# A change to a kernel

A Trainium2 kernel in raw Bass. Each change is traced through the code before it is run; then its result is given, and at the end why.

## The inputs

From the reference program:

~~~python
kernel_name = 'mk_gnn_preln_d4_gnn_r8_22ed6f'
~~~

The reference program's inputs, by name, type and shape:

~~~text
x: float32 [6250, 64]
src: int32 [200000]
dst: int32 [200000]
edge_attr_16: float32 [200000, 16]
edge_attr_8: float32 [200000, 8]
edge_weight: float32 [200000]
L0_gnn_W: float32 [3, 64, 64]
L0_gnn_b: float32 [3, 64]
L1_gnn_W1: float32 [64, 80]
L1_gnn_W2: float32 [64, 64]
L1_gnn_att_l: float32 [64]
L1_gnn_att_r: float32 [64]
L1_gnn_bias: float32 [64]
L1_gnn_ln_gamma: float32 [64]
L1_gnn_ln_beta: float32 [64]
L2_gnn_W1: float32 [136, 64]
L2_gnn_b1: float32 [64]
L2_gnn_W2: float32 [64, 64]
L2_gnn_b2: float32 [64]
L3_gnn_W: float32 [64, 64]
L3_gnn_attn_l: float32 [64]
L3_gnn_attn_r: float32 [64]
L3_gnn_bias: float32 [64]
~~~

## The kernel

This version passes the check below. Parts that the changes do not touch are left out, as marked.

~~~python
import math
from contextlib import ExitStack
import numpy as np
import concourse.bass as bass
from concourse import mybir
F32 = mybir.dt.float32
I32 = mybir.dt.int32
BF16 = mybir.dt.bfloat16
ALU = mybir.AluOpType
ACT = mybir.ActivationFunctionType
AX = mybir.AxisListType
P = 128
N_NODES = 6250
N_EDGES = 200000
D = 64
LAYERS = 3
D16, D8 = 16, 8
T = -(-N_NODES // P)
TP = -(-T // 4) * 4
# ... lines 20 to 23 left out
BODY = 16
LAG = 8
CA = 4
BODY_A = 8
NGR = KC // 2
NCH = NGR // BODY
# ... lines 30 to 33 left out
SCHED = 7
# ... lines 35 to 38 left out
ROW = D + 1
NGA = KC // CA
NA = -(-(-(-N_EDGES // (CA * P)) + T - 1) // BODY_A) * BODY_A
ITER_A = NA // BODY_A
RING_A = 8
PEELED_A = 9
RING = 4
COLS = RING * 2 * BODY
ITER = NG // BODY
# ... lines 48 to 57 stand in the diff
NO_SCORE = -2.0 ** 60
BIG = 2.0 ** 100
START = 2.0 ** 90
# ... lines 61 to 70 left out
C_ID, C_TRI, C_IOTA, C_ONE, C_BIN, C_GRP = 0, P, 2 * P, 3 * P, 4 * P, 4 * P + NB
# ... lines 72 to 74 left out
C_ROW = C_MID + NB
# ... lines 76 to 79 left out
def need(eng, sem, value):
    if isinstance(value, int) and value <= 0:
        return
    eng.wait_ge(sem, value)
class Own:
    def __init__(self, eng, sem):
        self.eng, self.sem, self.n = eng, sem, 0
    def wait(self):
        need(self.eng, self.sem, self.n)
    def count(self, instruction):
        instruction.then_inc(self.sem, 1)
        self.n = self.n + 1
def build(nc, d, out):
    with ExitStack() as ctx:
        def sb(name, shape, dt=F32):
            return ctx.enter_context(nc.sbuf_tensor(name, shape, dt))
        def sem(name):
            return ctx.enter_context(nc.semaphore(name))
        X = sb("X", [P, TP, D])
        MASK_END = CA * NA
        EB_END = MASK_END + BODY * 2 * D8
        G_START = max(EB_END, 7 * KC - COLS * ROW)
        UZ_START = G_START + COLS * ROW
# ... lines 103 to 109 left out
        G = area[:, G_START:UZ_START].rearrange("p (s c) -> p s c", c=ROW)
# ... lines 111 to 115 left out
        small = {n: sb("n_" + n, [P, TP]) for n in
# ... lines 117 to 153 left out
        quads = sb("quads", [1, P * SCHED // 4], I32)
        const = sb("const", [P, C_ALL])
        ident, tri = const[:, C_ID:C_ID + P], const[:, C_TRI:C_TRI + P]
# ... lines 157 to 161 left out
        own_row = const[:, C_ROW:C_ROW + 1]
# ... lines 163 to 180 left out
        ve = sb("ve", [P, D16])
        HB = sb("HB", [P, LAYERS, D])
# ... lines 183 to 189 stand in the diff
        OHB = sb("OHB", [P, 8, 2, P], BF16)
# ... lines 191 to 197 stand in the diff
        V_A = V[:, :, :, :].rearrange("p r s c -> p (r s c)").rearrange("p (r s c) -> p r s c", r=2, s=CA)
        RES = sb("RES", [P, LAG + NA + BODY_A])
        RESw = sb("RESw", [P, BODY_A + LAG])
        DLw = sb("DLw", [P, 2 * BODY])
        u_, w_, arg_ = (sb("e_" + n, [P, 8, CA]) for n in ("u", "w", "arg"))
# ... lines 203 to 216 left out
        chosen = sb("chosen", [P, ON_CHIP])
        code = OHB[:, :, :, :].rearrange("p q s c -> p (q s c)")[:, 0:ON_CHIP * P]
# ... lines 219 to 241 left out
        bank = [ctx.enter_context(nc.psum_tensor(f"bank{i}", [P, 512], F32)) for i in range(8)]
        ps_x = [bank[0], bank[1]]
        ps_m = [bank[2], bank[7]]
        ps_e = [bank[3], bank[4]]
# ... lines 246 to 252 stand in the diff
        e8_items = nc.dram_tensor("e8_items", (P, NG * 2 * D8), F32).ap()
        packed_rows = packed.rearrange("p s c -> (p s) c")
        packed_groups = packed.rearrange("p (g s) c -> p g s c", s=2)
        packed_groups_a = packed.rearrange("p (g s) c -> p g s c", s=CA)
# ... lines 257 to 262 left out
        cleared, quads_made = sem("cleared"), sem("quads_made")
        e8_out = [sem("e8_out0"), sem("e8_out1")]
        e8_in, group_in, src_made, rows_here = sem("e8_in"), sem("group_in"), sem("src_made"), sem("rows_here")
# ... lines 266 to 278 left out
        ut_ready, y_ready, y_copied = sem("ut_ready"), sem("y_ready"), sem("y_copied")
        table_made, table_stored = sem("table_made"), sem("table_stored")
        idx_ready = [sem("idx_ready0"), sem("idx_ready1")]
        gathered = [[sem(f"gathered{h}_{q}") for q in range(BODY)] for h in (0, 1, 2)]
        taken_e, squared_e, tile_made_e, tile_ready_e = sem("taken_e"), sem("squared_e"), sem("tile_made_e"), sem("tile_ready_e")
        chosen_ready_e, code_spread_e, code_ready_e = sem("chosen_ready_e"), sem("code_spread_e"), sem("code_ready_e")
        tile_used_e = sem("tile_used_e")
        go = sem("go")
# ... lines 287 to 292 stand in the diff
        zr_ready, agg_ready, acc_done = sem("zr_ready"), sem("agg_ready"), sem("acc_done")
        oht_ready, pre_ready, r_ready = sem("oht_ready"), sem("pre_ready"), sem("r_ready")
# ... lines 295 to 301 stand in the diff
        def n_items(n):
            return NA if PLAN[n][0] == ATT else NG
        ITEMS_BEFORE = [sum(n_items(m) for m in range(n)) for n in range(PASSES)]
        ROWS_BEFORE = [sum(NGA if PLAN[m][0] == ATT else NGR for m in range(n)) for n in range(PASSES + 1)]
        SHARED = {3: 0, 4: NA, 5: NA + NG}
        WINDOWS = {3: 0, 4: 2 * ITER_A + 1, 5: 2 * ITER_A + 1 + ITER}
        def fetched(n):
            return BODY - {GCN: ON_CHIP, MLP: ON_CHIP_E, ATT: 0}[PLAN[n][0]] // 2
# ... lines 310 to 315 stand in the diff
            if on_chip:
                with nc.Fori(1, NCH, engines=[eng.engine], hint_back_edge=True) as i:
                    body(None, i, True)
            with nc.Fori(NCH if on_chip else 1, ITER, engines=[eng.engine], hint_back_edge=True) as i:
# ... lines 320 to 342 left out
        def values(eng, what, n, top):
# ... lines 344 to 346 left out
            return [eng.snap(r, donate=True, min_val=0, max_val=top) for r in regs]
        def items_of(eng, i, back, top):
            return values(eng, sched[0:1, ds(i * BODY + (LAG - back), BODY + back)], BODY + back, top)
# ... lines 350 to 357 stand in the diff
        @block.sync
        def _(sp):
            sp.dma_start(const[:, :], d["constants"]).then_inc(s_const, 16)
            sp.dma_start(dst_raw, d["dst"]).then_inc(s_dst, 16)
# ... lines 362 to 377 left out
            sp.wait_ge(cleared, 1)
            for to, what in small_loads:
                sp.dma_start(to, what).then_inc(s_w, 16)
            sp.dma_start(gid, d["group_ids"]).then_inc(s_gid, 16)
            sp.dma_start(X[:, 0:T, :], d["x"]).then_inc(s_x, 16)
            sp.wait_ge(sched_made, 2)
            sp.dma_start(sched_d.rearrange("(p j) -> p j", p=P), sched_i[:, :]).then_inc(sched_stored, 16)
            sp.wait_ge(sched_stored, 16)
            sp.dma_start(sched[0:1, LAG:LAG + P * SCHED], sched_d.rearrange("(a n) -> a n", a=1)).then_inc(sched_loaded, 16)
            sp.dma_start(sched_ad.rearrange("(p j) -> p j", p=P), sched_ai[:, :]).then_inc(sched_stored, 16)
            sp.wait_ge(sched_stored, 32)
            sp.dma_start(sched_a[0:1, LAG:LAG + P * SCHED_A], sched_ad.rearrange("(a n) -> a n", a=1)).then_inc(sched_loaded, 16)
            sp.wait_ge(pos_made, 1)
            for h in range(2):
                sp.dma_start(slab[:, h, :, :], d["payload"][:, h * SLAB:(h + 1) * SLAB, :]).then_inc(slab_in[h], 16)
                sp.dma_start(slab_pos[:, h, :], pos[:, h * SLAB:(h + 1) * SLAB]).then_inc(slab_in[h], 16)
            for j in range(len(PLACED)):
                sp.wait_ge(pos_made, j + 1)
                with sp.Fori(max(sum(PLACED[:j]), 1), sum(PLACED[:j + 1])) as i:
                    for h in range(2):
                        sp.wait_ge(scattered[h], i * (16 * SLAB))
                        at = i * (2 * SLAB) + h * SLAB
                        sp.dma_start(slab[:, h, :, :], d["payload"][:, bass.ds(at, SLAB), :]).then_inc(slab_in[h], 16)
                        sp.dma_start(slab_pos[:, h, :], pos[:, bass.ds(at, SLAB)]).then_inc(slab_in[h], 16)
            for n in range(PASSES):
                sp.wait_ge(table_made, n + 1)
                sp.dma_start(table.rearrange("(p t) c -> p (t c)", p=P),
                             (Y if n else ACC)[:, :, :].rearrange("p t c -> p (t c)")).then_inc(table_stored, 16)
                def indices(i, h):
                    if n == 0:
                        sp.wait_ge(src_made, i + 1)
                    sp.dma_start(idx[:, h, :], SRC[:, ds(i * (2 * BODY) + BODY * h, BODY)]).then_inc(idx_ready[h], 16)
                def rows_of(i, last):
# ... lines 411 to 421 stand in the diff
                        else:
                            sp.wait_ge(taken_e, i + 1)
                        sp.sem_inc(rows_here, 1)
# ... lines 425 to 429 left out
            sp.wait_ge(out_made, 1)
            full = N_NODES // P
            sp.dma_start(out[0:full * P, :].rearrange("(t p) c -> p t c", p=P), X[:, 0:full, :]).then_inc(out_stored, 16)
            sp.dma_start(out[full * P:N_NODES, :], X[0:N_NODES - full * P, full, :]).then_inc(out_stored, 16)
            sp.wait_ge(out_stored, 32)
        @block.gpsimd
        def _(pool):
            with pool.Fori(0, KC // (2 * SLAB)) as i:
                for h in range(2):
                    pool.wait_ge(slab_in[h], i * 32 + 32)
                    pool.sem_inc(go, 1)
# ... lines 441 to 444 left out
            for n, (kind, kb) in enumerate(PLAN):
# ... lines 446 to 448 left out
                def gathers(i, slot):
                    for h in range(2):
                        pool.wait_ge(idx_ready[h], i * 16 + 16 * (n * NCH + 1))
                        for q in range(BODY // 2 * h, min(BODY // 2 * (h + 1), fetched(n))):
                            if kind != ATT:
                                need(pool, used, i * (BODY * each) + ((before_n + q - BODY + 1) * each - late))
# ... lines 455 to 461 stand in the diff
                                    in_offset=bass.IndirectOffsetOnAxis(ap=idx[:, h, j:j + 1], axis=0),
                                ).then_inc(gathered[LANDS[n]][q], 16)
                if kind == ATT:
# ... lines 465 to 471 left out
                with pool.Fori(0, NCH // RING) as i:
                    for k in range(RING):
                        gathers(i * RING + (k + 1), (k + 1) % RING)
# ... lines 475 to 480 stand in the diff
                instruction.then_inc(fn_arg, 1)
                asked[0] += 1
                v.wait_ge(fn_res, asked[0])
            def nodes(tile):
                return tile[:, :]
# ... lines 486 to 505 left out
            def move(to, a):
                return v.tensor_scalar(to, a, 1.0, None, ALU.mult)
# ... lines 508 to 614 left out
            first, items_a = RES[:, LAG:LAG + NA], gid[:, 0:NA]
# ... lines 616 to 685 left out
            def product_starts():
                own.wait()
                v.tensor_copy(small["res"][:, 0:1], small["r"][:, 0:1]).then_inc(mm_src, 1)
            def each_step(evict):
# ... lines 690 to 692 left out
                for i in range(STEPS_N):
                    v.wait_ge(y_ready, STEPS_N * m + i + 1)
                    width = {3: D + 2, 4: 2 * D, 5: D, 6: D + 2}[m]
                    got = ps_ty[i % 2][:, 0:4 * width].rearrange("p (t c) -> p t c", t=4)
                    evict(slice(4 * i, 4 * i + 4), got).then_inc(y_copied, 1)
# ... lines 698 to 703 left out
                own.wait()
                v.wait_ge(y_copied, STEPS_N * mm_asked[0])
# ... lines 706 to 712 stand in the diff
                gb = ITEMS_BEFORE[n]
                eb = SHARED.get(n)
                def weighted_one_hot(g, u, i, q, quad):
# ... lines 716 to 726 left out
                def attributes(g, u, r):
                    need(v, mt_ready, g + (eb - 7))
                    move(E8S[:, r, :], e8_flat[:, u, :]).then_inc(el_ready, 1)
                def choose(i, made=None):
# ... lines 731 to 734 left out
                    move(chosen[:, :], SRC[:, ds(at, ON_CHIP)]).then_inc(chosen_ready, 1)
                def tile_hots(i, u):
# ... lines 737 to 752 stand in the diff
                    need(v, code_spread_e, i)
                    at = i * (2 * BODY) + (2 * BODY - ON_CHIP_E)
                    move(chosen_e, SRC[:, ds(at, ON_CHIP_E)]).then_inc(chosen_ready_e, 1)
# ... lines 756 to 762 left out
                def take_rows_e(i):
                    v.wait_ge(tile_used_e, i * T + T)
                    need(v, h_done, i * (3 * BODY) + 3 * kb)
                    got = ps_rows_e[:, 0:6 * D].rearrange("p (s k c) -> p s c k", s=2, k=3)
                    q = BODY - 1
                    v.tensor_reduce(G[:, on_chip_col(i, q), 0:D], got, AX.X, ALU.add).then_inc(taken_e, 1)
                def hidden(g, r, col):
# ... lines 770 to 772 left out
                    v.tensor_tensor(H[:, r, :, :], ps_e[r % 2][:, 0:2 * D].rearrange("p (s c) -> p s c", s=2),
                                    G_groups[:, bass.ds(col, 1), :, 0:D].rearrange("p a s c -> p (a s) c"), ALU.add).then_inc(h_done, 1)
# ... lines 775 to 780 left out
                    v.scalar_tensor_tensor(H[:, r, :, :], H[:, r, :, :], 0.0, RB[:, r, :, 0, 0:D],
                                           ALU.max, ALU.subtract).then_inc(h_done, 1)
                    yield
                def rest(g, r):
# ... lines 785 to 801 left out
                def step(u, i, t, cols, quad, on_chip):
                    def live(back):
                        return not isinstance(i, int) or 0 <= BODY * i + u - back < NG
# ... lines 805 to 807 left out
                    if kind == MLP:
                        first = hidden(g - 4, (u - 4) % 4, cols[u - 4 + LAG]) if live(4) else iter(())
# ... lines 810 to 828 left out
                    if on_chip:
                        tile_hots(i, u)
                    if live(0):
# ... lines 832 to 838 stand in the diff
                def split_attributes(i):
                    need(v, el_ready, i * BODY + eb)
# ... lines 841 to 843 left out
                    first, second, last = E8P[:, :, 0:6:2, :], E8P[:, :, 1:6:2, :], E8P[:, :, 6:8, :]
                    e0 = i * 4 + 1
                    v.tensor_copy(first, raw.unsqueeze(2).to_broadcast(three)).then_inc(split_done, 1)
                    v.wait_ge(split_done, e0)
                    v.tensor_tensor(e8_rest[:, :, :], raw, E8P[:, :, 0, :], ALU.subtract).then_inc(split_done, 1)
                    v.wait_ge(split_done, e0 + 1)
                    v.tensor_copy(second, e8_rest[:, :, :].unsqueeze(2).to_broadcast(three)).then_inc(split_done, 1)
                    v.wait_ge(split_done, e0 + 2)
                    v.tensor_tensor(last, e8_rest[:, :, :].unsqueeze(2).to_broadcast([P, BODY, 2, 2 * D8]),
                                    E8P[:, :, 1, :].unsqueeze(2).to_broadcast([P, BODY, 2, 2 * D8]),
                                    ALU.subtract).then_inc(split_done, 1)
                    v.wait_ge(split_done, e0 + 3)
                def windows(i):
                    if kind == GCN:
                        return
                    last = isinstance(i, int) and i == ITER
                    need(v, oh_ready, i * BODY + gb)
                    if not last:
                        if kind == MLP:
                            split_attributes(i)
                        move(DLw[:, :], DL[:, bass.ds(i * (2 * BODY), 2 * BODY)]).then_inc(win_done, 1)
                    v.wait_ge(win_done, i + (WINDOWS[n] + (0 if last else 1)))
# ... lines 866 to 933 left out
            def att_pass(n):
                kb, gb, eb = PLAN[n][1], ITEMS_BEFORE[n], SHARED[n]
                slope = SLOPES[n]
                sr = small_ring
                own_score = EAV if n == 3 else MASK
                def own_scores(g, u, r, words):
                    need(v, v_ready, g * 2 + (2 * kb - 14))
                    if u % 4 == 0:
                        v.wait_ge(rows_here, (words[u + 3 + LAG] & 511) + (ROWS_BEFORE[n] + 1))
                    scores = GA_groups[:, bass.ds(words[u + LAG] & 63, 1), :, D].rearrange("p a s -> p (a s)")
                    v.tensor_tensor(EL[:, r, :], scores, own_score[:, ds(g * CA, CA)], ALU.add).then_inc(el_ready, 1)
# ... lines 945 to 949 left out
                def largest(g, r):
                    v.wait_ge(x_ready, g + (kb + 1))
                    need(v, dm_done, g + (kb - 7))
# ... lines 953 to 988 stand in the diff
                    got = GA_groups[:, bass.ds(slot, 1), :, 0:D].rearrange("p a s c -> p (a s) c")
                    v.tensor_tensor(ZR_A[:, r % 2, :, 0:D], got,
                                    ZR_A[:, r % 2, :, D].unsqueeze(2).to_broadcast([P, CA, D]), ALU.mult).then_inc(zr_ready, 1)
# ... lines 992 to 998 left out
                def windows(i):
                    last = isinstance(i, int) and i == ITER_A
# ... lines 1001 to 1007 stand in the diff
                    def live(back):
# ... lines 1009 to 1014 stand in the diff
                    if live(4):
                        weigh(g - 4, (u - 4) % 8, words[u - 4 + LAG] & 63)
                    if live(2):
# ... lines 1018 to 1020 left out
                    if live(2):
                        bound(g - 2, (u - 2) % 8)
                    next(edges, None)
# ... lines 1024 to 1033 stand in the diff
                            windows(i)
                            body.words = values(v, sched_a[0:1, ds(i * BODY_A, BODY_A + LAG)], BODY_A + LAG, T * 512 + 511)
                        step(u, i, body.words)
# ... lines 1037 to 1039 left out
                v.wait_ge(rows_here, ROWS_BEFORE[n + 1])
            def three_parts(parts, what, rest):
                own.wait()
                own.count(v.tensor_copy(parts[0], what))
                tt(rest, what, parts[0], ALU.subtract)
                own.wait()
                own.count(v.tensor_copy(parts[1], rest))
# ... lines 1047 to 1053 stand in the diff
            q_, r_, a_, b_, c_, e_, s_ = (nodes(small[k]) for k in ("q", "r", "a", "b", "c", "e", "s"))
            norm_to(r_, U[:, :, :])
            product_starts()
# ... lines 1057 to 1241 left out
            def attention(n):
                def take(at, got):
                    own.count(v.tensor_tensor(small["er"][:, at], got[:, :, ROW], small["a"][:, at], ALU.mult))
                    return scaled(Y[:, at, :], got[:, :, 0:ROW], at)
                centre_and_start()
# ... lines 1247 to 1252 stand in the diff
                recip(c_, c_)
                tt(U[:, :, :], ACC[:, :, 0:D], wide(small["c"]), ALU.mult)
# ... lines 1255 to 1266 left out
            v.tensor_copy(small["c"][:, 0:1], small["r"][:, 0:1]).then_inc(table_made, 1)
# ... lines 1268 to 1282 left out
            v.tensor_tensor(X[:, :, :], X[:, :, :], U[:, :, :], ALU.add).then_inc(out_made, 1)
        @block.scalar
        def _(a):
# ... lines 1286 to 1293 left out
            def node_product(m, n, evict, between, func=ACT.Copy):
# ... lines 1295 to 1298 left out
                def copied(i, b):
                    a.wait_ge(y_ready, STEPS_N * m + i + 1)
                    got = ps_ty[b][:, 0:4 * n].rearrange("p (t c) -> p t c", t=4)
                    evict(slice(4 * i, 4 * i + 4), got).then_inc(y_copied, 1)
# ... lines 1303 to 1322 left out
            def att_pass(n):
                kb, gb, eb = PLAN[n][1], ITEMS_BEFORE[n], SHARED[n]
                sr = small_ring
                def weights(g, r):
                    a.wait_ge(arg_ready, g + (kb + 1))
# ... lines 1328 to 1334 stand in the diff
                    a.wait_ge(dm_done, g + (kb + 1))
                    a.activation(sr["corr"][:, r:r + 1], sr["dm"][:, r:r + 1], ACT.Exp, scale=-1.0).then_inc(p_ready, 1)
                def matrices(g, q, r):
# ... lines 1338 to 1340 left out
                    for c in range(CA):
                        o = a.activation(V_A[:, r % 2, c, :], OHB_A[:, q, c, :], ACT.Identity, scale=-BIG,
                                         bias=EL[:, r, c:c + 1])
                        if c % 2 == 1:
                            o.then_inc(v_ready, 1)
# ... lines 1346 to 1353 stand in the diff
                        if not isinstance(i, int) or 0 <= BODY_A * i + u - 1 < NA:
                            matrices(i * BODY_A + (u - 1), (u - 1) % 4, (u - 1) % 8)
                        if not isinstance(i, int) or 0 <= BODY_A * i + u - 3 < NA:
                            weights(i * BODY_A + (u - 3), (u - 3) % 8)
                steps_a(a, body, 3)
            def mlp_pass(n):
                kb, eb = PLAN[n][1], SHARED[n]
                n_a, n_v = len(odd_tiles), len(even_tiles)
                def codes(i):
# ... lines 1363 to 1365 left out
                    a.activation(code_e, ps_code_e[:, 0:ON_CHIP_E * P], ACT.Identity, bias=own_row).then_inc(code_ready_e, 1)
                def tiles(i, u):
# ... lines 1368 to 1370 left out
                    for tile in here:
                        need(a, tile_used_e, i * T + max(tile - RING_E + 1, 0))
                        a.activation(tile_hot_e(tile), code_e, ACT.Square, scale=-1.0, bias=bins[:, tile:tile + 1]).then_inc(squared_e, 1)
                    for tile in here:
                        a.wait_ge(squared_e, i * n_a + (odd_tiles.index(tile) + 1))
                        a.activation(tile_hot_e(tile), tile_hot_e(tile), ACT.Relu, scale=-1.0, bias=ones[:, 0:1]).then_inc(tile_made_e, 1)
                def transposed(g, r):
# ... lines 1378 to 1381 left out
                    a.activation(E8T[:, r % 4, :], ps_m[r % 2][:, GE:GE + P], ACT.Copy).then_inc(oht_ready, 1)
# ... lines 1383 to 1403 left out
                a.wait_ge(quads_made, 1)
# ... lines 1405 to 1415 left out
                for u in range(BODY):
                    body(u, ITER - 1, False, last=True)
                body(0, ITER, False, last=True)
# ... lines 1419 to 1425 stand in the diff
                    code_made(n, i)
            def second_pass():
                half = BODY_A // 2
# ... lines 1429 to 1447 left out
            def first_pass():
                half = BODY // 2
                def fetch(j):
                    group = items_of(a, j, 0, TOP)
                    for h in range(2):
                        need(a, unpacked, j * 2 + h)
                        need(a, e8_out[h], j * 16)
                        for k in range(half):
                            a.dma_start(pack_buf[h][:, 2 * k:2 * k + 2, :],
                                        packed_groups[:, bass.ds(group[h * half + k] & 1023, 1), :, :].rearrange("p a s c -> p (a s) c")).then_inc(pack_in[h], 16)
# ... lines 1458 to 1528 left out
        def _(pe):
# ... lines 1530 to 1538 left out
            def node_product(m, weight, n, source=U):
                def transposed(i, b):
                    need(pe, ut_ready, STEPS_N * m + i - 1)
                    for k in range(2):
                        pair = source[:, 4 * i + 2 * k:4 * i + 2 * k + 2, :].rearrange("p t c -> p (t c)")
# ... lines 1544 to 1562 left out
                o.then_inc(agg_ready, 1)
            def gcn_pass(n):
                def spread(i):
# ... lines 1566 to 1585 stand in the diff
                    if u is None or u == 0:
                        body.cols = Slots(items_of(pe, i, 0, TOP))
                    for u in range(BODY) if u is None else [u]:
# ... lines 1589 to 1614 left out
            def att_pass(n):
# ... lines 1616 to 1622 left out
                def matrix(g, r):
                    need(pe, a_done, g * 3 + (3 * kb - 5))
                    for c in range(CA):
                        if c % 2 == 0:
                            pe.wait_ge(v_ready, g * 2 + (2 * kb + 1 + c // 2))
                        o = pe.transpose(ps_x[r % 2][:, c * P:(c + 1) * P], V_A[:, r % 2, c, :], ident)
                    o.then_inc(x_ready, 1)
# ... lines 1630 to 1638 stand in the diff
                    need(pe, acc_done, g + (gb - 1))
                    for c in range(CA):
                        o = pe.matmul(ps_a[r % 2][:, 0:ROW], OH_A[:, q, c, :], ZR_A[:, r % 2, c, :], start=c == 0, stop=c == CA - 1)
                    o.then_inc(agg_ready, 1)
                def body(u, i):
                    for u in range(BODY_A) if u is None else [u]:
                        def live(back):
                            return not isinstance(i, int) or 0 <= BODY_A * i + u - back < NA
# ... lines 1647 to 1656 left out
            def mlp_pass(n):
                kb, eb = PLAN[n][1], SHARED[n]
                def attributes(g, r):
                    pe.wait_ge(el_ready, g + (eb + 1))
                    pe.matmul(ps_m[r % 2][:, GE:GE + P], E8S[:, r, :], ident_b[:, :], start=True, stop=True).then_inc(mt_ready, 1)
# ... lines 1662 to 1680 left out
                def step(u, i, t, on_chip):
                    def live(back):
                        return not isinstance(i, int) or 0 <= BODY * i + u - back < NG
# ... lines 1684 to 1783 left out
~~~

## The check

Each version is built for the chip and then run in the instruction-level simulator with its race detector on. The run must end, and the outputs must be finite and agree with the reference within bounds. A version can fail by a data race, a semaphore race, a deadlock, NaN or inf, wrong values, a read of memory that it has not written, or a refusal by the build. The simulator fills memory that was never written with NaN and refuses most reads of bytes that still belong to an earlier tile.

## Change 1, to the kernel above

~~~diff
--- before.py
+++ after.py
@@ -48,10 +48,11 @@
 PASSES = 6
 PIECE = BODY
 AHEAD = 2
-ON_CHIP = 4
+ON_CHIP = 5
 ON_CHIP_E = 2
 RING_E = 7
-SLOTS = 8
+SLOTS = 6
+TILES_C = 5
 TILES_A_STEP = 4
 STEPS_N = TP // 4
 PAD_TILES = TP - T
@@ -183,7 +184,7 @@
         hb_sq = sb("hb_sq", [P, LAYERS, D])
         hb_small = {n: sb("hb_" + n, [P, LAYERS]) for n in ("arg", "r", "t", "norm", "y2")}
         OHT = sb("OHT", [P, 8, GE], BF16)
-        OHT_A = OHT[:, :, :].rearrange("p r e -> p (r e)").bitcast(F32).rearrange("p (r s c) -> p r s c", r=2, s=CA)
+        OHT_A = OHT[:, :, :].rearrange("p r e -> p (r e)").rearrange("p (r s c) -> p r s c", r=4, s=CA)
         ut = OHT[:, :, :].rearrange("p r e -> p (r e)").bitcast(F32).rearrange("p (b e) -> p b e", b=4)
         idx = sb("idx", [P, 2, BODY], I32)
         OH = sb("OH", [P, 8, 2, P])
@@ -191,7 +192,11 @@
         OH_A = OH[:, :, :, :].rearrange("p q s c -> p (q s c)").rearrange("p (q s c) -> p q s c", q=4, s=CA)
         OHB_A = OHB[:, :, :, :].rearrange("p q s c -> p (q s c)").rearrange("p (q s c) -> p q s c", q=4, s=CA)
         EL = sb("EL", [P, 8, CA])
-        pair = sb("pair", [P, 8, 2])
+        words6 = sb("words6", [P, 8, 7])
+        upper6 = words6[:, :, :].rearrange("p r k -> p (r k)").bitcast(BF16).rearrange("p (r k h) -> p r k h", k=7, h=2)
+        both = sb("both", [P, 2, CA, 2])
+        er4 = sb("er4", [P, TP, 4])
+        er3 = sb("er3", [P, TP, 3], BF16)
         E8S = sb("E8S", [P, 8, P], BF16)
         small_ring = {n: sb("r_" + n, [P, 8]) for n in ("dm", "corr", "gm", "a1", "a2")}
         V = sb("V", [P, 4, 2, P])
@@ -246,7 +251,7 @@
         ps_a = [bank[5], bank[6]]
         ps_tt = [bank[5], bank[0]]
         ps_ty = [bank[6], bank[1]]
-        ps_code = bank[4]
+        ps_code = [bank[4][:, c * P:(c + 1) * P] for c in range(4)] + [bank[1][:, 0:P]]
         ps_rows = [bank[2], bank[3], bank[7], bank[0]]
         ps_code_e, ps_rows_e = bank[1], bank[0]
         packed = nc.dram_tensor("packed", (P, NS, PAY), F32).ap()
@@ -287,6 +292,7 @@
         oh_ready, el_ready, x_ready = sem("oh_ready"), sem("el_ready"), sem("x_ready")
         mt_ready, v_ready, of_edge = sem("mt_ready"), sem("v_ready"), sem("of_edge")
         a_done, b_done, e_done, h_done = sem("a_done"), sem("b_done"), sem("e_done"), sem("h_done")
+        last_made, split_made = sem("last_made"), sem("split_made")
         rest_done, split_done = sem("rest_done"), sem("split_done")
         dm_done = sem("dm_done")
         shift_ready, arg_ready, p_ready = sem("shift_ready"), sem("arg_ready"), sem("p_ready")
@@ -295,7 +301,7 @@
         out_made, out_stored = sem("out_made"), sem("out_stored")
         chosen_ready, code_spread, code_ready = sem("chosen_ready"), sem("code_spread"), sem("code_ready")
         tile_ready, tile_used = sem("tile_ready"), sem("tile_used")
-        taken = [sem(f"taken{k}") for k in range(ON_CHIP // 2)]
+        taken = [sem(f"taken{k}") for k in range(3)]
         GCN, ATT, MLP = "gcn", "att", "mlp"
         PLAN = [(GCN, 0), (GCN, NG), (GCN, 2 * NG), (ATT, 0), (MLP, 0), (ATT, NA)]
         SLOPES = {3: 0.01, 5: 0.2}
@@ -310,6 +316,8 @@
         LANDS = [0, 0, 0, 1, 2, 1]
         def landed(n):
             return 32 * NCH * LANDS[:n].count(LANDS[n])
+        def row_place(c):
+            return (2, 0) if c == 0 else ((c - 1) // 2, (c - 1) % 2 * 3 * D)
         def steps(eng, body, lag, on_chip=False):
             for u in range(BODY):
                 body(u, 0, on_chip)
@@ -350,8 +358,8 @@
         def quads_of(eng, i):
             return values(eng, quads[0:1, ds(i * (BODY // 4), BODY // 4 + 1)], BODY // 4 + 1, NGR - 1)
         def need_rows(eng, n, quad, u, i):
-            if u % 4 == 2 or (u == 0 and isinstance(i, int)):
-                eng.wait_ge(rows_here, (quad[(u + 2) // 4 if u else 0] & 1023) + (ROWS_BEFORE[n] + 1))
+            if u % 4 == 1 or (u == 0 and isinstance(i, int)):
+                eng.wait_ge(rows_here, (quad[(u + 3) // 4] & 1023) + (ROWS_BEFORE[n] + 1))
         def ds(start, size):
             return slice(start, start + size) if isinstance(start, int) else bass.ds(start, size)
         block = ctx.enter_context(nc.Block())
@@ -411,11 +419,17 @@
                     for h in range(2):
                         end = min(BODY // 2 * (h + 1), fetched(n))
                         for q in range(BODY // 2 * h, end):
+                            if PLAN[n][0] == GCN and q == end - 1 and h == 1:
+                                sp.wait_ge(gathered[LANDS[n]][q], i * 16 + (landed(n) // 2 + 16))
+                                continue
                             sp.wait_ge(gathered[LANDS[n]][q], i * 32 + (landed(n) + 32))
                             if PLAN[n][0] != ATT or q % 2 == 1:
                                 sp.sem_inc(rows_here, 1)
                         if not last:
                             indices(i + 1, h)
+                    if PLAN[n][0] == GCN:
+                        sp.wait_ge(taken[2], i + (n * NCH + 1))
+                        sp.sem_inc(rows_here, 1)
                     for q in range(fetched(n), BODY):
                         if PLAN[n][0] == GCN:
                             sp.wait_ge(taken[q - fetched(n)], i + (n * NCH + 1))
@@ -455,7 +469,7 @@
                             elif q % 2 == 0:
                                 need(pool, used, i * BODY_A + (before_n + q // 2 - 2 * BODY_A + 1))
                             pool.sem_inc(go, 1)
-                            for c in range(2):
+                            for c in range(1 if kind == GCN and q == fetched(n) - 1 else 2):
                                 j = 2 * q - BODY * h + c
                                 pool.indirect_dma_start(
                                     out=(GA if kind == ATT else G)[:, slot * 2 * BODY + 2 * q + c, :], out_offset=None, in_=table,
@@ -475,6 +489,8 @@
         @block.vector
         def _(v):
             own = Own(v, dve_done)
+            def upper(word):
+                return word.bitcast(BF16)[:, 1:2]
             asked = [0]
             mm_asked = [0]
             def ask(instruction):
@@ -706,7 +722,7 @@
             def clear_sums():
                 own.wait()
                 own.count(v.memset(ACC[:, :, :], 0.0))
-                own.count(v.memset(pair[:, :, :], START))
+                own.count(v.memset(words6[:, :, :], START))
                 own.wait()
             def run_pass(n):
                 kind, kb = PLAN[n]
@@ -737,16 +753,18 @@
                     j = i * T + n * NCH * T
                     if u == 0:
                         v.wait_ge(code_ready, i + (n * (NCH + 1) + 1))
-                    for tile in range(u * TILES_A_STEP, min((u + 1) * TILES_A_STEP, T)):
+                    for tile in range(u * TILES_C, min((u + 1) * TILES_C, T)):
                         need(v, tile_used, j + max(tile - SLOTS + 1, 0))
                         v.tensor_scalar(tile_hot(tile), code, float(tile), None, ALU.is_equal).then_inc(tile_ready, 1)
                 def take_rows(i):
                     v.wait_ge(tile_used, i * T + (n * NCH * T + T))
                     need(v, agg_ready, i * BODY + gb)
-                    for k in range(ON_CHIP // 2):
-                        q = BODY - ON_CHIP // 2 + k
+                    for k in range(2):
                         got = ps_rows[k][:, 0:6 * D].rearrange("p (s k c) -> p s c k", s=2, k=3)
-                        v.tensor_reduce(G[:, on_chip_col(i, q), 0:D], got, AX.X, ALU.add).then_inc(taken[k], 1)
+                        v.tensor_reduce(G[:, on_chip_col(i, BODY - 2 + k), 0:D], got, AX.X, ALU.add).then_inc(taken[k], 1)
+                    got = ps_rows[2][:, 0:3 * D].rearrange("p (s k c) -> p s c k", s=1, k=3)
+                    at = ds((i & (RING - 1)) * (2 * BODY) + (2 * BODY - ON_CHIP), 1)
+                    v.tensor_reduce(G[:, at, 0:D], got, AX.X, ALU.add).then_inc(taken[2], 1)
                 def on_chip_col(i, q):
                     return ds((i & (RING - 1)) * (2 * BODY) + 2 * q, 2)
                 def choose_e(i):
@@ -832,7 +850,7 @@
                         weighted_one_hot(g, u, i, u % 8, quad)
                     if on_chip and u == 10:
                         choose(i + 1, body.made(i))
-                    if on_chip and u == 13:
+                    if on_chip and u == 11:
                         take_rows(i)
                     if live(lag):
                         add_up(g - lag, (u - lag) % 8, t[u - lag + LAG])
@@ -953,36 +971,46 @@
                     v.tensor_reduce(sr["gm"][:, r:r + 1], ps_x[r % 2][:, :], AX.X, ALU.max).then_inc(a_done, 1)
                 def node_score(g, r, t):
                     need(v, of_edge, g + (kb - 7))
-                    move(pair[:, r, 0:1], small["er"][:, bass.ds(t, 1)]).then_inc(b_done, 1)
+                    move(words6[:, r, 0:4], er4[:, bass.ds(t, 1), :].rearrange("p a k -> p (a k)")).then_inc(b_done, 1)
                 def bound(g, r):
                     v.wait_ge(a_done, g * 3 + (3 * kb + 1))
                     v.wait_ge(b_done, g + (kb + 1))
-                    v.tensor_scalar(sr["a1"][:, r:r + 1], pair[:, r, 0:1], sr["gm"][:, r:r + 1], -1.0,
+                    v.tensor_scalar(sr["a1"][:, r:r + 1], words6[:, r, 0:1], sr["gm"][:, r:r + 1], -1.0,
                                     ALU.add, ALU.mult).then_inc(a_done, 1)
                 def sloped_bound(g, r):
                     v.wait_ge(a_done, g * 3 + (3 * kb + 2))
                     v.scalar_tensor_tensor(sr["a2"][:, r:r + 1], sr["a1"][:, r:r + 1], slope, sr["a1"][:, r:r + 1],
                                            ALU.mult, ALU.min).then_inc(a_done, 1)
                 def shift(g, r, u):
-                    last, first = pair[:, (r - 1) % 8, 1:2], RESw[:, u + LAG:u + LAG + 1]
+                    last, first = words6[:, (r - 1) % 8, 4:5], RESw[:, u + LAG:u + LAG + 1]
+                    now, rest = words6[:, r, 4:5], words6[:, r, 5:6]
                     v.wait_ge(a_done, g * 3 + (3 * kb + 3))
-                    need(v, shift_ready, g + kb)
+                    need(v, last_made, g + kb)
                     need(v, dm_done, g + (kb - 6))
-                    v.scalar_tensor_tensor(pair[:, r, 1:2], last, first, sr["a2"][:, r:r + 1],
-                                           ALU.max, ALU.min).then_inc(shift_ready, 1)
+                    v.scalar_tensor_tensor(now, last, first, sr["a2"][:, r:r + 1], ALU.max, ALU.min).then_inc(last_made, 1)
+                    yield
+                    v.wait_ge(last_made, g + (kb + 1))
+                    v.tensor_tensor(rest, now, upper(now), ALU.subtract).then_inc(split_made, 1)
+                    yield
+                    v.wait_ge(split_made, g + (kb + 1))
+                    v.tensor_tensor(words6[:, r, 6:7], rest, upper(rest), ALU.subtract).then_inc(shift_ready, 1)
+                    yield
                 def exponents(g, r):
-                    e0 = g * 2 + 2 * kb
-                    nodes_of = ps_e[r % 2][:, 0:2 * CA].rearrange("p (s k) -> p k s", k=2)
+                    e0 = g * 3 + 3 * kb
                     v.wait_ge(of_edge, g + (kb + 1))
-                    v.tensor_tensor(u_[:, r, :], EL[:, r, :], nodes_of[:, 0, :], ALU.add).then_inc(e_done, 1)
+                    v.tensor_reduce(both[:, r % 2, :, :], ps_e[r % 2][:, 0:6 * CA].rearrange("p (s n k) -> p s n k", n=2, k=3),
+                                    AX.X, ALU.add).then_inc(e_done, 1)
                     yield
                     v.wait_ge(e_done, e0 + 1)
+                    v.tensor_tensor(u_[:, r, :], EL[:, r, :], both[:, r % 2, :, 0], ALU.add).then_inc(e_done, 1)
+                    yield
+                    v.wait_ge(e_done, e0 + 2)
                     v.scalar_tensor_tensor(w_[:, r, :], u_[:, r, :], slope, u_[:, r, :],
                                            ALU.mult, ALU.max).then_inc(e_done, 1)
                     yield
                     need(v, p_ready, g + (kb - 7))
-                    v.wait_ge(e_done, e0 + 2)
-                    v.tensor_tensor(arg_[:, r, :], w_[:, r, :], nodes_of[:, 1, :], ALU.add).then_inc(arg_ready, 1)
+                    v.wait_ge(e_done, e0 + 3)
+                    v.tensor_tensor(arg_[:, r, :], w_[:, r, :], both[:, r % 2, :, 1], ALU.add).then_inc(arg_ready, 1)
                     yield
                 def weigh(g, r, slot):
                     v.wait_ge(p_ready, g + (kb + 1))
@@ -1001,7 +1029,7 @@
                     need(v, oh_ready, i * BODY_A + gb)
                     if not last:
                         move(DLw[:, :], DLA[:, ds(i * (CA * BODY_A), CA * BODY_A)]).then_inc(win_done, 1)
-                    need(v, shift_ready, i * BODY_A + (kb - 2) if not isinstance(i, int) or i > 0 else kb)
+                    need(v, last_made, i * BODY_A + (kb - 2) if not isinstance(i, int) or i > 0 else kb)
                     move(RESw[:, :], RES[:, ds(i * BODY_A, BODY_A + LAG)]).then_inc(win_done, 1)
                     v.wait_ge(win_done, i * 2 + (WINDOWS[n] + (1 if last else 2)))
                 def step(u, i, words):
@@ -1009,6 +1037,7 @@
                         return not isinstance(i, int) or 0 <= BODY_A * i + u - back < NA
                     g = i * BODY_A + u
                     edges = exponents(g - 3, (u - 3) % 8) if live(3) else iter(())
+                    running = shift(g - 2, (u - 2) % 8, u - 2) if live(2) else iter(())
                     if live(0):
                         own_scores(g, u, u % 8, words)
                         one_hot(g, u, u % 4)
@@ -1024,10 +1053,12 @@
                     if live(2):
                         sloped_bound(g - 2, (u - 2) % 8)
                     next(edges, None)
-                    if live(2):
-                        shift(g - 2, (u - 2) % 8, u - 2)
+                    next(running, None)
+                    next(edges, None)
+                    next(running, None)
                     if live(5):
                         add_up(g - 5, (u - 5) % 8, words[u - 5 + LAG] >> 9)
+                    next(running, None)
                 def body(u, i):
                     for u in range(BODY_A) if u is None else [u]:
                         if u == 0:
@@ -1047,7 +1078,7 @@
                 tt(parts[2], rest, parts[1], ALU.subtract)
             v.wait_ge(sched_loaded, 32)
             words_of = sched[0:1, LAG:LAG + P * SCHED].rearrange("a (n f) -> a n f", f=4)
-            v.tensor_scalar(quads[0:1, :], words_of[:, :, 1], 1023, None, ALU.bitwise_and).then_inc(quads_made, 1)
+            v.tensor_scalar(quads[0:1, :], words_of[:, :, 0], 1023, None, ALU.bitwise_and).then_inc(quads_made, 1)
             v.wait_ge(quads_made, 1)
             v.wait_ge(s_x, 16)
             layer_input()
@@ -1247,6 +1278,12 @@
                 each_step(take)
                 own.wait()
                 v.memset(Y[:, T:TP, D:ROW], NO_SCORE).then_inc(table_made, 1)
+                er3_k = [er3[:, :, k] for k in range(3)]
+                three_parts(er3_k, nodes(small["er"]), nodes(small["a"]))
+                own.wait()
+                own.count(v.tensor_copy(er4[:, :, 1:4], er3[:, :, :]))
+                own.count(v.tensor_copy(er4[:, :, 0], nodes(small["er"])))
+                own.wait()
                 att_pass(n)
                 ts(c_, ACC[:, :, D], 0.0, None, ALU.is_equal)
                 tt(c_, c_, ACC[:, :, D], ALU.add)
@@ -1328,7 +1365,7 @@
                     a.wait_ge(shift_ready, g + (kb + 1))
                     need(a, agg_ready, g + (gb - 1))
                     need(a, acc_done, g + (gb - 7))
-                    last = pair[:, (r - 1) % 8, 1:2]
+                    last = words6[:, (r - 1) % 8, 4:5]
                     need(a, p_ready, g + (kb - 7))
                     a.activation(sr["dm"][:, r:r + 1], sr["a2"][:, r:r + 1], ACT.Relu, scale=-1.0, bias=last).then_inc(dm_done, 1)
                     a.activation(ZR_A[:, r % 2, :, D], arg_[:, r, :], ACT.Exp)
@@ -1346,8 +1383,8 @@
                     need(a, agg_ready, g + (gb - 3))
                     a.activation(OH_A[:, q, :, :], OHB_A[:, q, :, :], ACT.Identity, scale=-1.0, bias=ones[:, 0:1])
                     a.wait_ge(mt_ready, g + (eb + 1))
-                    need(a, of_edge, g + (kb - 1))
-                    a.activation(OHT_A[:, r % 2, :, :], ps_m[r % 2][:, :].rearrange("p (s c) -> p s c", s=CA),
+                    need(a, of_edge, g + (kb - 3))
+                    a.activation(OHT_A[:, r % 4, :, :], ps_m[r % 2][:, :].rearrange("p (s c) -> p s c", s=CA),
                                  ACT.Identity, scale=-1.0, bias=ones[:, 0:1]).then_inc(oht_ready, 1)
                 def body(u, i):
                     for u in range(BODY_A) if u is None else [u]:
@@ -1419,7 +1456,8 @@
             def code_made(n, i):
                 a.wait_ge(code_spread, i + (n * (NCH + 1) + 1))
                 need(a, tile_ready, i * T + n * NCH * T)
-                a.activation(code, ps_code[:, 0:ON_CHIP * P], ACT.Identity, bias=own_row).then_inc(code_ready, 1)
+                a.activation(code[:, 0:4 * P], bank[4][:, :], ACT.Identity, bias=own_row)
+                a.activation(code[:, 4 * P:5 * P], ps_code[4], ACT.Identity, bias=own_row).then_inc(code_ready, 1)
             def codes(n):
                 code_made(n, 0)
                 with a.Fori(1, NCH + 1) as i:
@@ -1566,20 +1604,21 @@
                     pe.wait_ge(chosen_ready, i + (n * (NCH + 1) + 1))
                     need(pe, code_ready, i + n * (NCH + 1))
                     for c in range(ON_CHIP):
-                        o = pe.matmul(ps_code[:, c * P:(c + 1) * P], chosen[:, c:c + 1].to_broadcast([P, P]), ident,
+                        o = pe.matmul(ps_code[c], chosen[:, c:c + 1].to_broadcast([P, P]), ident,
                                       start=True, stop=True)
                     o.then_inc(code_spread, 1)
                 def rows_from_table(i, u):
                     if u == 0:
-                        for k in range(ON_CHIP // 2):
+                        for k in range(3):
                             need(pe, taken[k], i + n * NCH)
-                    for tile in range(u * TILES_A_STEP, min((u + 1) * TILES_A_STEP, T)):
+                    for tile in range(u * TILES_C, min((u + 1) * TILES_C, T)):
                         pe.wait_ge(tile_ready, i * T + (n * NCH * T + tile + 1))
                         for c in range(ON_CHIP):
-                            o = pe.matmul(ps_rows[c // 2][:, c % 2 * 3 * D:(c % 2 + 1) * 3 * D],
+                            k, at = row_place(c)
+                            o = pe.matmul(ps_rows[k][:, at:at + 3 * D],
                                           tile_hot(tile)[:, c * P:(c + 1) * P],
                                           table_parts[:, tile, :, :].rearrange("p k c -> p (k c)"),
-                                          start=tile == 0 and c % 2 == 0, stop=tile == T - 1 and c % 2 == 1)
+                                          start=tile == 0 and at == 0, stop=tile == T - 1 and (k == 2 or at > 0))
                         o.then_inc(tile_used, 1)
                 spread(0)
                 def body(u, i, on_chip):
@@ -1630,9 +1669,9 @@
                 def to_edges(g, r):
                     pe.wait_ge(oht_ready, g + (eb + 1))
                     pe.wait_ge(shift_ready, g + (kb + 1))
-                    need(pe, arg_ready, g + (kb - 1))
+                    need(pe, e_done, g * 3 + (3 * kb - 5))
                     for c in range(CA):
-                        o = pe.matmul(ps_e[r % 2][:, 2 * c:2 * c + 2], OHT_A[:, r % 2, c, :], pair[:, r, :], start=True, stop=True)
+                        o = pe.matmul(ps_e[r % 2][:, 6 * c:6 * c + 6], OHT_A[:, r % 4, c, :], upper6[:, r, 1:7, 1], start=True, stop=True)
                     o.then_inc(of_edge, 1)
                 def sums_a(g, q, r):
                     pe.wait_ge(zr_ready, g + (kb + 1))
~~~

### Trace

1. Hunks in order.
 - Constants: `ON_CHIP` 4 to 5, `SLOTS` 8 to 6, new `TILES_C = 5`.
 - `OHT_A` becomes bf16 with four slots.
 - `pair` is replaced by `words6`/`upper6`; new `both`, `er4`, `er3`.
 - `ps_code` becomes five pieces, the fifth in bank 1.
 - New semaphores `last_made`, `split_made`; `taken` has three; `row_place`.
 - `need_rows` moves to u%4==1, and `quads` takes word 0 of each four.
 - SP and Pool: pair q=13 of a GCN chunk gathers one column and waits `taken[2]`.
 - Vector: `upper`, the memset, `TILES_C`, `take_rows` with three reductions at u==11.
 - Attention: `node_score`, `shift` in three stages, `exponents` in four, the window wait, the step order, the `er` parts.
 - ACT: `last`, the `OHT_A` wait, two code copies.
 - PE: `spread`, `rows_from_table`, `to_edges`.

2. Columns. `fetched` for GCN is 16 - 5//2 = 14, so q runs 0..13. q=13 gathers c=0 only, column 26. `take_rows` writes 32-5 = 27, 28..29 and 30..31. All 32 columns are covered once. `row_place` gives c=0 (2,0), c=1 (0,0), c=2 (0,192), c=3 (1,0), c=4 (1,192), which matches the reductions: k=0 to q=14, k=1 to q=15, k=2 to column 27. `got` is [P,1,64,3], reduced to [P,1,64].

3. Gather counts. `gathered[0][13]` gets 16 a chunk. The wait is `i * 16 + (landed(n) // 2 + 16)`, and landed is 0, 32·NCH, 64·NCH for n = 0, 1, 2, halved to 0, 16·NCH, 32·NCH. That agrees. The wait stands before `indices(i + 1, 1)`, so `idx` is not overwritten under a gather. `rows_here` still gets 13 + 1 + 2 = 16 a chunk.

4. Can `need_rows` now release a reader early? Word 0 gives `quads[j]` = item 4j. u=1 waits for item 4 and covers 1..4; u=5 for item 8; u=9 for item 12; u=13 for item 16 and so the next u=0. An integer i at u=0 uses quad[0], item 0. Coverage is unbroken, and index 4 is the last of the five words loaded.

5. Can it hang in GCN? At u=9 item 12 needs at most group 12, count 13: pairs q=0..12, fully gathered. At u=13 item 16 needs `taken` of the same chunk, and `take_rows(i)` now stands at u=11. Tiles: 49 at 5 a step end at u=9 on Vector and PE, so `tile_used` completes before 11 needs it. Closed for GCN.

6. The same moved wait serves MLP, if its step uses it. There the chunk's last pair needs `taken_e`, and u=13 may demand it one step sooner than the old u=14. At which u `take_rows_e` is called is left out, as is who calls `need_rows` there. If it stood at u=13 behind the wait, the first chunk would hang. The printed lines do not decide this.

7. Accumulation in the row banks. Start is at tile 0 with `at == 0`; c=2 and c=4 come after c=1 and c=3 cleared their bank, so they overwrite at tile 0. The Trainium skill (PSUM) states that `first_mm` clears bits over the bank, not data, which is this idiom. c=0 has bank 7 alone. Each stop lands at tile 48.

8. Bank 1 for code piece 4. It is also `ps_ty[1]`. After the last code, ACT reads it in `code_made(n, NCH)`; the next product writes it only after PE has ACT's `ut_ready`, by ACT's place in its program a later instruction, and the skill's ScalarE queue is strict FIFO. Before a pass, Vector waits on `y_copied`, then makes `chosen_ready`, on which `spread` waits. The first code copy has no increment; the second, behind it on ACT, carries it.

9. Slots. 6·640 = 3840 elements against 8·512 = 4096. `code` takes 640 of OHB's 2048. The body of `tile_hot` is left out. The reuse wait `tile - SLOTS + 1` fits six.

10. `OHT_A`: 8·256 = 2048 bf16 = 4·4·128. The write of g waits `of_edge` g-3, that is, item g-4, the last user of slot g%4. PE reads `r % 4`. Both matmul operands are bf16.

11. `words6`: words 1..3 hold the bf16 parts of er as fp32, whose upper half is exact; word 4 is the shift, 5 = word 4 minus its upper half, 6 = word 5 minus its upper half. Three truncated 8-bit pieces carry 24 bits. `upper6[:, r, 1:7, 1]` has six columns; `ps_e` gets 24 and is read as s=4, n=2, k=3. Values are right, and START = 2^90 is exact and finite.

12. Hazards in `words6`. Words 0..3 wait `of_edge` g-7 (PE finished g-8). Word 4 waits `dm_done` g-6 (ACT finished item g-7, the reader of slot g-8). The same-engine reads after writes of words 4 and 5 wait on `last_made` and `split_made`. The slot before item 0 is slot 7, set by the memset. `to_edges` waits on the third stage. RESw waits for `last_made` 8i-2, items to 8i-3, as the shift lag of 2 asks.

13. `exponents`: e_done rises 3 per item; waits e0+1, +2, +3. PE waits 3g+3kb-5 = 3(g-2)+3kb+1, the reduce of g-2, which alone reads `ps_e`. `both[r % 2]` of g is rewritten after `weigh(g-1)` waited on `p_ready`, which follows `arg_ready` of g-1. Four stages need four `next(edges)`: three are printed, and the old three-stage form with two printed implies one in the left-out lines.

14. Order in the step: `add_up(g-5)` now stands before the last shift stage, on which PE's `to_edges(g-2)` waits. That hangs only if PE issues sums of item U-5 after edges of U-2. The PE body is left out; `zr_ready` is produced at step lag 4, which lets PE use lag 4, ahead of it.

15. `er4`: `small["er"]` is written for all TP by 13 steps of four. `three_parts` writes er3 under own waits, then er4 in full before `att_pass`. The scratch `small["a"]` was read by `take`, finished by `y_copied`; later readers are not printed. Growth is near 1.4 KB; the total cannot be formed.

16. Weighing: every printed count closes. The riskiest new access is PE's read of `words6` through `upper6`, closed by `pe.wait_ge(shift_ready, g + (kb + 1))` behind the third stage. What remains is a possible hang in MLP at u=13 or at `add_up`, neither shown by a printed line. The forecast is that it passes.

Verdict before the run: it passes the check (chance of passing: 69 in 100).

### Result

The version passed the check. It also gave the right result on a Trainium2 chip.

## Why change 1 passed

A near version failed with a data race:

~~~text
PsumBankConflict: PSUM bank conflict (core 0): PE WRITE(bank0) and the earlier Activation READ(bank0) both use PSUM bank 0, partitions 0-31, and nothing orders them: the earlier instruction is Activation instruction #1172 and engine PE is only synchronized with Activation instructions through #1152.
Prior Instruction I-23711 : ACT Activation out=[dt.bfloat16@OHB_set+512:[[2048, 128], [1, 128]]] in=[dt.float32@bank0_set:[[512, 128], [1, 128]], dt.float32@const_set+626:[[627, 128], [1, 1]], 1, 0] func=ActivationFunctionType.Identity  update:S[code_ready]++1
[cut]
~~~

From that version to this one (the hunks that bear on the fault; 14 others are left out):

~~~diff
--- before.py
+++ after.py
@@ -248,5 +252,5 @@
         ps_tt = [bank[5], bank[0]]
         ps_ty = [bank[6], bank[1]]
-        ps_code = [bank[4][:, c * P:(c + 1) * P] for c in range(4)] + [bank[0][:, 0:P]]
+        ps_code = [bank[4][:, c * P:(c + 1) * P] for c in range(4)] + [bank[1][:, 0:P]]
         ps_rows = [bank[2], bank[3], bank[7], bank[0]]
         ps_code_e, ps_rows_e = bank[1], bank[0]
~~~

The fragile place is the fifth code piece, `ps_code[4]`. `spread` writes it on PE and `code_made` reads it on ACT, and the bank also serves other phases.

The near version put it in `bank[0]`, which is also `ps_tt[1]`. Its message names ACT's read of bank 0 into `OHB_set+512`, which is the copy `code[:, 4 * P:5 * P]`, and a later PE write with nothing between. PE had ACT only through #1152, while the read was #1172.

The PE instruction is not named. It is likely the transpose of step 1 in the next `node_product`. There `need(pe, ut_ready, STEPS_N * m + i - 1)` with i = 1 asks only for earlier products' counts, so ACT's last code copy is not covered.

This version uses `[bank[1][:, 0:P]]`, which is `ps_ty[1]`. A product can enter it only after its transposed input has been copied. If ACT makes that copy, it stands behind `code_made` on ACT's queue. The copy and PE's wait are left out.

The deciding rule is the message's: two engines on one PSUM bank and partitions need an order. The Trainium skill (PSUM) says the same per bank and quadrant. The 14 other near-diff hunks are not printed. The printed hunk alone takes the fifth piece out of bank 0, the bank that the message names.

The trace in hindsight. The forecast was right. Step 8 decided it: it saw that bank 1 is also `ps_ty[1]` and that the next product writes it only behind ACT's `ut_ready`. That is the order bank 0 lacked. It leaned on left-out lines for the product's wait and for who raises `ut_ready`.



Step 6 (the MLP wait at u=13), step 13 (a fourth `next(edges)` inferred) and step 14 (PE's lag for `sums_a`) rested on left-out lines. The pass settles that none of them hangs in this build. Step 9 left the body of `tile_hot` open and step 15 the later use of `small["a"]` and the space total. The build, the checked values and the chip run show no harm from them.

To carry over. When a PSUM piece moves to a bank that serves other phases, find that bank's first writer in the next phase and check that its own wait reaches the piece's last reader. A transpose target written ahead of the copies may have no such wait, while the product target behind those copies does.
